# A change to a kernel

A Trainium2 kernel in raw Bass. Each change is traced through the code before it is run; then its result is given, and at the end why.

## The inputs

The reference program's inputs, by name, type and shape:

~~~text
x: float32 [2, 256, 512]
ctx_4096: float32 [2, 512, 512]
L0_attn_norm_w: float32 [512]
L0_attn_in_proj_w: float32 [18560, 512]
L0_attn_conv_w: float32 [10240, 4]
L0_attn_conv_b: float32 [10240]
L0_attn_dt_bias: float32 [128]
L0_attn_A_log: float32 [128]
L0_attn_Dp: float32 [128]
L0_attn_gnorm_w: float32 [8192]
L0_attn_out_proj_w: float32 [512, 8192]
L0_xattn_Wq: float32 [512, 512]
L0_xattn_Wk: float32 [512, 128]
L0_xattn_Wv: float32 [512, 128]
L0_xattn_Wo: float32 [512, 512]
L0_ffn_gate_w: float32 [513, 3]
L0_ffn_gate_b: float32 [3]
L0_ffn_w1: float32 [3, 512, 512]
L0_ffn_b1: float32 [3, 512]
L0_ffn_w2: float32 [3, 512, 512]
L0_ffn_b2: float32 [3, 512]
~~~

## The kernel

This version passes the check below. Parts that the changes do not touch are left out, as marked.

~~~python
from contextlib import ExitStack
import concourse.bass as bass
from concourse import mybir
ALU = mybir.AluOpType
ACT = mybir.ActivationFunctionType
AX = mybir.AxisListType
F32 = mybir.dt.float32
BF16 = mybir.dt.bfloat16
F32R = mybir.dt.float32r
P = 128
NB, SEQ, D = 2, 256, 512
T = NB * SEQ
TT = T // P
KD = D // P
HEADS, HD, GROUPS, NST = 128, 64, 8, 128
DIN = HEADS * HD
TILES = DIN // P
U = TILES // GROUPS
HG = HEADS // GROUPS
KC = 4
GCH = DIN // GROUPS
EPS = 1e-5
EB = SEQ
CS = 512
# ... lines 25 to 27 left out
KVW = KVH * AD
SCALE = AD ** -0.5
NE = 3
VIS = int(SEQ * 0.3)
# ... lines 32 to 37 stand in the diff
        x_acc = ctx.enter_context(nc.sbuf_tensor("x_acc", [P, TT, D], F32))
        early = EarlyInputs(nc, ctx)
        ssm_block(nc, A, x_acc, early)
        attention_ffn_block(nc, A, x_acc, early)
class EarlyInputs:
    def __init__(self, nc, ctx):
        self.space = ctx.enter_context(nc.sbuf_tensor("early_space", [P, HG * T], F32))
        self.loaded = ctx.enter_context(nc.semaphore("early_loaded"))
        at = 0
        def place(width):
            nonlocal at
            part = self.space[:, at:at + KD * width].rearrange("p (k o) -> p k o", k=KD)
            at += KD * width
            return part
        self.ctxT, self.wk, self.wv, self.wq = place(CT), place(KVW), place(KVW), place(D)
def ssm_block(nc, A, x_acc, early):
    acs_rows = nc.dram_tensor("acs_rows", [HEADS, T], F32).ap()
    exp_acs = nc.dram_tensor("exp_acs", [HEADS, NB, P], F32).ap()
    with ExitStack() as ctx:
        def sb(name, shape, dt=F32):
            return ctx.enter_context(nc.sbuf_tensor(name, shape, dt))
        def sem(name):
            return ctx.enter_context(nc.semaphore(name))
        def bank(name):
            return ctx.enter_context(nc.psum_tensor(name, [P, 512], F32))
        proj_ps = [bank("proj_ps0"), bank("proj_ps1")]
        tr_ps = bank("tr_ps")
        y_ps = bank("y_ps")
# ... lines 66 to 68 left out
        ones = sb("ones", [P, P])
        norm_w = sb("norm_w", [P, KD])
        conv_w = sb("conv_w", [P, TILES + 2 * GROUPS, KC])
        conv_b = sb("conv_b", [P, TILES + 2 * GROUPS])
        d_skip = sb("d_skip", [P, TILES])
        gnorm = sb("gnorm", [P, TILES])
        dt_bias = sb("dt_bias", [P, 1])
        a_log = sb("a_log", [P, 1])
        h_hi = sb("h_hi", [P, KD, T], F32R)
# ... lines 78 to 84 stand in the diff
        wo_raw = sb("wo_raw", [P, 2, 2, D])
        wo_hi = sb("wo_hi", [P, 2, D], F32R)
        wo_lo = sb("wo_lo", [P, 2, D], F32R)
        off_mat = sb("off_mat", [P, 2, 2, NB, P])
        bT = sb("bT", [P, T])
        cT = sb("cT", [P, T])
        cb = sb("cb", [P, T])
        cb_off = sb("cb_off", [P, NB, P])
        m_mat = sb("m_mat", [P, HG, T])
        conv_acc = sb("conv_acc", [P, 2, T])
        hid = sb("hid", [P, 2, T])
        gate = sb("gate", [P, 2, T])
        hc = sb("hc", [P, 2, TT, P])
        hcd = sb("hcd", [P, 2, NB, P])
        y_tmp = sb("y_tmp", [P, 2, T])
        y_hi = sb("y_hi", [P, 2, T], F32R)
        y_lo = sb("y_lo", [P, 2, T], F32R)
        sq = sb("sq", [P, T])
        sq_sum = sb("sq_sum", [P, T])
        mean_sq = sb("mean_sq", [P, TT])
        rstd_g = sb("rstd_g", [P, TT])
        minus_half = sb("minus_half", [P, 8])
# ... lines 107 to 122 left out
        dtT = m_mat[:, 11, :]
        acs = m_mat[:, 12, :]
        decT = m_mat[:, 14, 0:NB * P]
        eT = m_mat[:, 14, NB * P:2 * NB * P]
        aT = m_mat[:, 15, :]
        sq_junk = y_tmp[:, 0, :]
        w_dt = gate[:, 0, :].rearrange("p (k o) -> p k o", k=KD)
        hT = [conv_acc[:, 0, :], conv_acc[:, 1, :], hid[:, 0, :], hid[:, 1, :]]
        x_tok = wo_raw[:].rearrange("p a b d -> p (a b) d")
# ... lines 132 to 138 stand in the diff
        pe_step = sem("pe_step")
        proj_ready = sem("proj_ready"); exp_done = sem("exp_done")
        tap_done = sem("tap_done"); conv_step = sem("conv_step"); conv_done = sem("conv_done")
        hid_ready = sem("hid_ready"); gate_done = sem("gate_done")
        tr_ready = sem("tr_ready"); hc_done = sem("hc_done"); hcd_done = sem("hcd_done")
        cb_ready = sem("cb_ready"); cb_done = sem("cb_done"); m_done = sem("m_done")
        y_ready = sem("y_ready"); within_done = sem("within_done")
        y_hi_done = sem("y_hi_done"); y_lo_done = sem("y_lo_done"); gated = sem("gated"); sq_done = sem("sq_done")
        squared = sem("squared"); wo_hi_done = sem("wo_hi_done"); wo_lo_done = sem("wo_lo_done"); ss_ready = sem("ss_ready"); ms_done = sem("ms_done")
        rstd_ready = sem("rstd_ready"); out_step = sem("out_step"); out_ready = sem("out_ready"); out_added = sem("out_added")
        block = ctx.enter_context(nc.Block())
        HV = 2 * PAIRS
        def hid_half(u):
            return 2 + 2 * u
        def gate_half(u):
            return 3 + 2 * u
        @block.sync
        def _(sp):
# ... lines 157 to 183 left out
            sp.wait_ge(vec_step, V["acs"])
# ... lines 185 to 188 left out
            sp.wait_ge(vec_step, V["start"])
# ... lines 190 to 195 left out
            def refill_w(g, j):
                sp.wait_ge(w_lo_done, HV * g + 2 * (j - WR) + 2)
                load_w(g, j)
            def refill_wo(g, q):
                sp.wait_ge(wo_lo_done, U * g + 2 * (q - 2) + 2)
                load_wo(g, q)
            def refill_tile(g, u, last):
                sp.wait_ge(y_ready, U * g + u + 1)
                if not last or u < U - 2:
# ... lines 205 to 232 stand in the diff
            nc.gpsimd.memset(minus_half[:], -0.5).then_inc(pool_step, 1)
# ... lines 234 to 301 stand in the diff
        def _(act):
            act.wait_ge(s_x, 16)
            for t in range(TT):
# ... lines 305 to 310 left out
            act.wait_ge(vec_step, V["u"])
            nc.scalar.activation(dt_abs, dt_u, ACT.Abs).then_inc(act_step, 1)
            act.wait_ge(act_step, 6)
            nc.scalar.activation(dt_e, dt_abs, ACT.Exp, scale=-1.0).then_inc(act_step, 1)
            act.wait_ge(vec_step, V["acs"])
            for b in range(NB):
                last = acs[:, b * EB + P - 1:b * EB + P]
                nc.scalar.activation(decT[:, b * P:(b + 1) * P], acs[:, b * EB:b * EB + P], ACT.Exp, bias=last,
                                     scale=-1.0).then_inc(act_step, 1)
            nc.scalar.activation(eT.rearrange("p (b t) -> p b t", b=NB),
                                 acs.rearrange("p (b t) -> p b t", b=NB)[:, :, P:2 * P], ACT.Exp).then_inc(act_step, 1)
            act.wait_ge(s_chan, 4 * 16)
# ... lines 323 to 327 left out
            def split_hi(g, n):
                j = n // 2
                act.wait_ge(w_loaded[j % WR], 16 * (PAIRS // WR * g + j // WR + 1))
                act.wait_ge(proj_ready, HV * g + n + 1)
                nc.scalar.copy(w_hi[:, n % WR].rearrange("p k o -> p (k o)"),
                               w_raw[:, j % WR, n % 2].rearrange("p k o -> p (k o)")).then_inc(w_hi_done, 1)
            def tap(g, n, col, ps):
                act.wait_ge(proj_ready, HV * g + (hid_half(n - 2) if n >= 2 else n) + 1 + WR)
                act.wait_ge(hid_ready, (U + 2) * g + max(n - 1, 0) + 1)
                nc.scalar.activation(conv_acc[:, n % 2, :], ps[:], ACT.Identity, bias=conv_b[:, col],
                                     scale=conv_w[:, col, KC - 1]).then_inc(tap_done, 1)
            def tap_b(g):
                tap(g, 0, bass.ds(TILES + g, 1), proj_ps[0])
            def tap_c(g):
                tap(g, 1, bass.ds(TILES + GROUPS + g, 1), proj_ps[1])
            def tap_hid(g, u):
                tap(g, 2 + u, bass.ds(g * U + u, 1), proj_ps[0])
# ... lines 345 to 347 left out
            def silu_bc(g, n):
                silu(g, n, bT[:] if n == 0 else cT[:])
            def silu_hid(g, u):
                silu(g, 2 + u, hid[:, u % 2, :])
            def silu_gate(g, u):
                act.wait_ge(proj_ready, HV * g + gate_half(u) + 1 + WR)
                nc.scalar.activation(gate[:, u % 2, :], proj_ps[1][:], ACT.Silu).then_inc(gate_done, 1)
            def scale_wo(g, u):
                if u % 2 == 0:
                    act.wait_ge(wo_loaded[u // 2 % 2], 16 * (2 * g + u // 4 + 1))
                if u >= 2:
                    act.wait_ge(out_step, (U - 1) * g + u - 1)
                nc.scalar.activation(wo_hi[:, u % 2, :], wo_raw[:, u // 2 % 2, u % 2, :], ACT.Copy,
                                     scale=gnorm[:, bass.ds(g * U + u, 1)]).then_inc(wo_hi_done, 1)
            def high_y(g, u):
                act.wait_ge(gated, U * g + u + 1)
                if u >= 2:
                    act.wait_ge(out_step, (U - 1) * g + u - 1)
                nc.scalar.copy(y_hi[:, u % 2, :], y_tmp[:, u % 2, :]).then_inc(y_hi_done, 1)
            def square(g, u):
                act.wait_ge(gated, U * g + u + 1)
# ... lines 369 to 378 stand in the diff
                                     ).then_inc(exp_done, 1)
# ... lines 380 to 447 stand in the diff
            def step(ins, name=None, wait=True):
                n[0] += 1
                ins.then_inc(vec_step, 1)
                if name:
                    assert V[name] == n[0], (name, n[0])
                if wait:
                    dve.wait_ge(vec_step, n[0])
            step(nc.vector.memset(ones[:], 1.0))
# ... lines 456 to 478 left out
            step(nc.vector.scalar_tensor_tensor(dtT, dt_u, 0.0, dt_s, ALU.max, ALU.add), "dtT")
            dve.wait_ge(act_step, 5)
            step(nc.vector.tensor_scalar(a_neg[:], a_exp[:], -1.0, None, ALU.mult))
            step(nc.vector.tensor_scalar(aT, dtT, a_neg[:], None, ALU.mult))
            for c in range(TT):
                step(nc.vector.tensor_tensor_scan(acs[:, c * P:(c + 1) * P], ones[:], aT[:, c * P:(c + 1) * P],
                                                  0.0, ALU.mult, ALU.add), "acs" if c == TT - 1 else None)
            dve.wait_ge(pe_step, E["dt_tr"])
            step(nc.vector.tensor_copy(dt_tok[:], tr_ps[:].rearrange("p (c h) -> p c h", c=TT)))
# ... lines 488 to 494 stand in the diff
            nc.vector.memset(lead[:, 6:7], 0.0).then_inc(proj_ready, WR)
            nc.vector.memset(lead[:, 7:8], 0.0).then_inc(sq_done, 1)
            for k in range(KD):
                dve.wait_ge(h_split, k + 1)
                nc.vector.tensor_tensor(h_lo[:, k, :], hT[k], h_hi[:, k, :].bitcast(F32), ALU.subtract
                                        ).then_inc(h_low, 1)
            def split_lo(g, n):
                dve.wait_ge(w_hi_done, HV * g + n + 1)
                nc.vector.tensor_tensor(w_lo[:, n % WR].rearrange("p k o -> p (k o)"),
                                        w_raw[:, n // 2 % WR, n % 2].rearrange("p k o -> p (k o)"),
                                        w_hi[:, n % WR].rearrange("p k o -> p (k o)").bitcast(F32), ALU.subtract
                                        ).then_inc(w_lo_done, 1)
# ... lines 507 to 521 left out
            def conv_bc(g, n, between=None):
                conv(g, n, bass.ds(TILES + GROUPS * n + g, 1), proj_ps[n], between)
            def conv_hid(g, u, between=None):
                conv(g, 2 + u, bass.ds(g * U + u, 1), proj_ps[0], between)
            def to_tokens(g, u):
                dve.wait_ge(tr_ready, U * g + u + 1)
                nc.vector.tensor_tensor(
                    hc[:, u % 2].rearrange("p c (h d) -> p c h d", h=2),
# ... lines 530 to 535 stand in the diff
            def within(g, u):
                dve.wait_ge(y_ready, U * g + u + 1)
                if u >= 2:
                    dve.wait_ge(y_lo_done, U * g + u - 1 + 1)
                    dve.wait_ge(squared, U * g + u - 1)
                nc.vector.scalar_tensor_tensor(y_tmp[:, u % 2, :], hid[:, u % 2, :],
                                               d_skip[:, bass.ds(g * U + u, 1)], y_ps[:], ALU.mult, ALU.add
                                               ).then_inc(within_done, 1)
            def low_wo(g, u):
                dve.wait_ge(wo_hi_done, U * g + u + 1)
                nc.vector.scalar_tensor_tensor(wo_lo[:, u % 2, :], wo_raw[:, u // 2 % 2, u % 2, :],
                                               gnorm[:, bass.ds(g * U + u, 1)], wo_hi[:, u % 2, :].bitcast(F32),
                                               ALU.mult, ALU.subtract).then_inc(wo_lo_done, 1)
            def odd_dif(g, u):
                dve.wait_ge(row_loaded[u], 16 * g + 16)
                row = m_mat[:, 2 * u + 1, :].rearrange("p (c t) -> p c t", c=TT)
# ... lines 552 to 629 stand in the diff
            for t in range(TT):
                step(nc.vector.bn_aggr(mv[:, t, :], bn6[:, t, :]), wait=t == TT - 1)
            step(nc.vector.tensor_scalar(ss[:], mv[:, :, 1], EPS, None, ALU.add), "var")
            dve.wait_ge(pool_step, 3)
            for t in range(TT):
                step(nc.vector.tensor_scalar(x_acc[:, t, :], x_acc[:, t, :], mv[:, t, 0:1], rs[:, t:t + 1],
                                             ALU.subtract, ALU.mult), "ln" if t == TT - 1 else None, wait=False)
        @block.tensor
        def _(pe):
            pe.wait_ge(vec_step, V["xn"])
            pe.wait_ge(s_const, 5 * 16)
            for k in range(KD):
                if k >= 2:
                    pe.wait_ge(vec_step, V["hT%d" % (k - 2)])
# ... lines 644 to 647 left out
            pe.wait_ge(vec_step, V["hT%d" % (KD - 1)])
# ... lines 649 to 664 left out
            pe.wait_ge(vec_step, V["start"])
            pe.wait_ge(h_low, KD)
            pe.wait_ge(s_chan, 4 * 16)
            def project(g, n, ks=range(KD)):
                ps = proj_ps[n % 2]
                if 0 in ks:
                    pe.wait_ge(w_lo_done, HV * g + n + 1)
                    if n == 0:
                        pe.wait_ge(conv_done, (U + 2) * g + 1)
                    elif n == 1:
                        pe.wait_ge(gate_done, U * g + 1)
                    elif n == 3:
                        pe.wait_ge(conv_done, (U + 2) * g + 2 + 1)
                    elif n % 2:
                        pe.wait_ge(gate_done, U * g + (n - 3) // 2 + 1)
# ... lines 680 to 682 left out
                for k in ks:
                    for i, (w, h) in enumerate(((w_hi, h_hi), (w_hi, h_lo), (w_lo, h_hi))):
                        ins = nc.tensor.matmul(ps[:], w[:, n % WR, k, :], h[:, k, :], start=k == 0 and i == 0,
# ... lines 686 to 708 stand in the diff
                    ins = nc.tensor.transpose(tr_ps[:, cols], hid[:, u % 2, cols], ident[:])
                ins.then_inc(tr_ready, 1)
            def within(g, u):
                if u == 0:
                    pe.wait_ge(cb_done, 2 * g + 1)
                else:
                    pe.wait_ge(within_done, U * g + u)
                pe.wait_ge(hc_done, U * g + u + 1)
                pe.wait_ge(m_done, HG * g + 2 * u + 2)
                pe.wait_ge(off_mat_done, U * g + u + 1)
                pe.wait_ge(hcd_done, U * g + u + 1)
                for c in range(TT):
                    cols = slice(c * P, (c + 1) * P)
# ... lines 722 to 731 left out
            def out_proj(g, u):
                pe.wait_ge(wo_lo_done, U * g + u + 1)
                pe.wait_ge(y_lo_done, U * g + u + 1 + 1)
                for t in range(TT):
                    if u == 0:
                        pe.wait_ge(out_added, TT * g + t + 1)
                    for i, (y, w) in enumerate(((y_hi, wo_hi), (y_hi, wo_lo), (y_lo, wo_hi))):
                        ins = nc.tensor.matmul(out_ps[t][:], y[:, u % 2, t * P:(t + 1) * P], w[:, u % 2, :],
                                               start=u == 0 and i == 0, stop=u == U - 1 and i == 2)
                    if u == U - 1:
# ... lines 742 to 784 stand in the diff
    TERMS = ((0, 0), (0, 1), (1, 0), (1, 1), (0, 2), (2, 0))
    ROWS = len(TERMS) * AD
    with ExitStack() as ctx:
        def sb(name, shape, dt=F32):
            return ctx.enter_context(nc.sbuf_tensor(name, shape, dt))
        def sem(name):
            return ctx.enter_context(nc.semaphore(name))
# ... lines 792 to 794 left out
        odd_ps = ctx.enter_context(nc.psum_tensor("odd_ps", [P, 512], F32))
# ... lines 796 to 810 left out
        first = sb("first", [P, P])
# ... lines 812 to 834 left out
        minus_half = sb("minus_halfb", [P, 8])
# ... lines 836 to 857 left out
        ones_set = sem("ones_set"); halves_set = sem("halves_set")
# ... lines 859 to 919 left out
        def _(pool):
# ... lines 921 to 926 left out
            def split_max(kv):
# ... lines 928 to 931 left out
                at = 5 * kv
# ... lines 933 to 953 left out
        def _(act):
# ... lines 955 to 971 left out
            def exps(kv, n):
                act.wait_ge(sc_ready, 8 * kv + n + 1)
                nc.scalar.activation(probs[:, n % 2, :], sc_ps[n % 2][:].rearrange("p a k -> p (a k)"), ACT.Exp
                                     ).then_inc(probs_done, 1)
# ... lines 976 to 1006 left out
        def _(dve):
# ... lines 1008 to 1016 left out
            for b in range(NB):
                cols = slice(b * CS, (b + 1) * CS)
# ... lines 1019 to 1083 left out
            def layernorm(n, done):
                at = 9 * n
# ... lines 1086 to 1112 left out
            sums = odd_ps[:, 0:2 * NB].rearrange("p (b s) -> p b s", b=NB)
# ... lines 1114 to 1164 left out
        def _(pe):
# ... lines 1166 to 1227 left out
            def values(kv, s, n):
# ... lines 1229 to 1233 left out
                for h in range(REP):
                    at = h * SEQ
# ... lines 1236 to 1343 left out
V = {"ms": 2, "xn": 6, "x2": 7, "hT0": 8, "hT1": 9, "hT2": 10, "hT3": 11, "u": 12, "dtT": 26, "acs": 32,
     "start": 35, "var": 44, "ln": 48}
S = {"eT": 10}
# ... lines 1347 to 1408 left out
~~~

## The check

Each version is built for the chip and then run in the instruction-level simulator with its race detector on. The run must end, and the outputs must be finite and agree with the reference within bounds. A version can fail by a data race, a semaphore race, a deadlock, NaN or inf, wrong values, a read of memory that it has not written, or a refusal by the build. The simulator fills memory that was never written with NaN and refuses most reads of bytes that still belong to an earlier tile. The race detector takes semaphore waits and drains, with what follows from them, as order. Queue order serves between TensorE's matmuls and transposes, except in the row-tile case below; on another engine it does not order a compute instruction's write after an earlier compute instruction's read, whatever the distance. It also counts as data races, when nothing orders them, two engines on one PSUM bank and 32-partition quadrant, reads included; two matmuls from different row tiles of one tiling mode into one bank and quadrant; and two Pool instructions in which different Q7 cores both read or both write the same 16 partitions, the cores being counted from each operand's start partition. A wait on an engine's compute instruction covers its earlier compute instructions. Most reads of SBUF or PSUM bytes last written under another tensor's name are refused, padding included.

## Change 1, to the kernel above

~~~diff
--- before.py
+++ after.py
@@ -32,6 +32,19 @@
 SEL_B = 35
 RING = 3
 PAIRS = U + 1
+SLOTS = PAIRS
+ABS_AT = {5: (0,), 6: (1,), 7: (2,), 8: (3, 4), 1: (5,), 2: (6,), 3: (7,)}
+ODD_AT = {4: (0,), 5: (1,), 6: (2,), 7: (3, 4), 0: (5,), 1: (6,), 2: (7,)}
+EXP_AT = {0: (0, 1, 2, 3), 4: (4, 5, 6, 7)}
+class Slot:
+    def __init__(self, s, g, before=None, new=True):
+        self.s, self.g, self.before, self.new = s, g, before, new
+    def tile(self, k):
+        u = self.s - k
+        if u >= 0:
+            return (self.g, u) if self.new and u < U else None
+        u += SLOTS
+        return (self.before, u) if self.before is not None and u < U else None
 WR = 3
 def decoder_program(nc, A):
     with ExitStack() as ctx:
@@ -78,7 +91,7 @@
         h_lo = sb("h_lo", [P, KD, T], F32R)
         dt_tok = sb("dt_tok", [P, TT, HEADS])
         acs_tok = sb("acs_tok", [P, TT, HEADS])
-        dec_tok = sb("dec_tok", [P, NB, HEADS])
+        dtd_tok = sb("dtd_tok", [P, NB, HEADS])
         w_raw = sb("w_raw", [P, WR, 2, KD, P])
         w_hi = sb("w_hi", [P, WR, KD, P], F32R)
         w_lo = sb("w_lo", [P, WR, KD, P], F32R)
@@ -132,7 +145,7 @@
         h_split = sem("h_split"); h_low = sem("h_low"); s_const = sem("s_const"); s_chan = sem("s_chan"); s_x = sem("s_x"); s_wdt = sem("s_wdt")
         w_loaded = [sem(f"w_loaded{i}") for i in range(WR)]
         w_hi_done = sem("w_hi_done"); w_lo_done = sem("w_lo_done")
-        row_loaded = [sem(f"row_loaded{u}") for u in range(U)]; dif_even = sem("dif_even"); dif_odd = sem("dif_odd"); abs_done = sem("abs_done")
+        row_loaded = [sem(f"row_loaded{u}") for u in range(U)]; dif_odd = sem("dif_odd"); abs_done = sem("abs_done")
         e_loaded = [sem(f"e_loaded{i}") for i in range(2)]; off_mat_done = sem("off_mat_done"); wo_loaded = [sem(f"wo_loaded{i}") for i in range(2)]
         scratch_out = sem("scratch_out");
         act_step = sem("act_step"); vec_step = sem("vec_step"); pool_step = sem("pool_step")
@@ -205,28 +218,32 @@
                     load_e(g + (u + 2) // U, (u + 2) % U)
                 if not last:
                     load_rows(g + 1, u)
+            def slot(at, last=False):
+                s, g = at.s, at.g
+                if s + 4 < PAIRS:
+                    refill_w(g, s + 4)
+                elif not last:
+                    refill_w(g + 1, s + 4 - PAIRS)
+                if s in (4, 6):
+                    refill_wo(g, s // 2)
+                elif s == 8 and not last:
+                    refill_wo(g + 1, 0)
+                elif s == 1 and at.before is not None:
+                    refill_wo(g, 1)
+                if at.tile(3):
+                    refill_tile(*at.tile(3), last)
             refill_w(0, 3)
-            def group(g, last):
-                refill_w(g, 4)
-                refill_w(g, 5)
-                for u in range(U - 1):
-                    if u < 3:
-                        refill_w(g, u + 6)
-                    elif not last:
-                        refill_w(g + 1, u - 3)
-                    if u in (1, 3):
-                        refill_wo(g, 2 + u // 2)
-                    elif u == 5 and not last:
-                        refill_wo(g + 1, 0)
-                    refill_tile(g, u, last)
-                if not last:
-                    refill_tile(g, U - 1, last)
-                    refill_wo(g + 1, 1)
+            for s in range(3):
+                slot(Slot(s, 0))
             with sp.Fori(0, GROUPS - 1) as g:
-                group(g, False)
+                for s in range(3, SLOTS):
+                    slot(Slot(s, g))
+                for s in range(3):
+                    slot(Slot(s, g + 1, g))
             for name, dst in (("wk", early.wk), ("ctxT", early.ctxT), ("wv", early.wv), ("wq", early.wq)):
                 sp.dma_start(dst, A[name]).then_inc(early.loaded, 16)
-            group(GROUPS - 1, True)
+            for s in range(3, SLOTS):
+                slot(Slot(s, GROUPS - 1), True)
             sp.wait_ge(vec_step, V["ln"])
         @block.gpsimd
         def _(pool):
@@ -234,68 +251,55 @@
             pool.wait_ge(pool_step, 1)
             pool.wait_ge(vec_step, V["ms"])
             nc.gpsimd.tensor_tensor(rs[:], ss[:], minus_half[:, 0:TT], ALU.pow).then_inc(pool_step, 1)
-            def even_dif(g, u):
-                pool.wait_ge(row_loaded[u], 16 * g + 16)
-                row = m_mat[:, 2 * u, :].rearrange("p (c t) -> p c t", c=TT)
-                nc.gpsimd.tensor_tensor(row, row, acs_tok[:, :, bass.ds(g * HG + 2 * u, 1)].to_broadcast([P, TT, P]),
-                                        ALU.subtract).then_inc(dif_even, 1)
-            pool.wait_ge(vec_step, V["start"])
-            for u in range(4):
-                even_dif(0, u)
-            def group(g, last):
-                def off_matrix(u):
-                    pool.wait_ge(e_loaded[u % 2], 16 * (U // 2 * g + u // 2 + 1))
-                    if u == 0:
-                        pool.wait_ge(cb_done, 2 * g + 2)
-                    nc.gpsimd.tensor_tensor(off_mat[:, u % 2], off_mat[:, u % 2],
-                                            cb_off[:].unsqueeze(1).to_broadcast([P, 2, NB, P]), ALU.mult
-                                            ).then_inc(off_mat_done, 1)
-                def decay(u):
-                    pool.wait_ge(hc_done, U * g + u + 1)
-                    for hh in range(2):
-                        ins = nc.gpsimd.tensor_tensor(
-                            hcd[:, u % 2, :, hh * HD:(hh + 1) * HD], hc[:, u % 2, 0:TT:2, hh * HD:(hh + 1) * HD],
-                            dec_tok[:, :, bass.ds(g * HG + 2 * u + hh, 1)].to_broadcast([P, NB, HD]), ALU.mult)
-                    ins.then_inc(hcd_done, 1)
-                def gated_y(u):
-                    pool.wait_ge(within_done, U * g + u + 1)
-                    pool.wait_ge(gate_done, U * g + u + 1 + 1)
-                    nc.gpsimd.tensor_tensor(y_tmp[:, u % 2, :], y_tmp[:, u % 2, :], gate[:, u % 2, :],
-                                            ALU.mult).then_inc(gated, 1)
-                def low_y(u):
-                    pool.wait_ge(y_hi_done, U * g + u + 1)
-                    nc.gpsimd.tensor_tensor(y_lo[:, u % 2, :], y_tmp[:, u % 2, :], y_hi[:, u % 2, :].bitcast(F32),
-                                            ALU.subtract).then_inc(y_lo_done, 1)
-                def add_sq(u):
-                    pool.wait_ge(squared, U * g + u + 1)
-                    if u:
-                        pool.wait_ge(sq_done, U * g + u + 1)
-                        nc.gpsimd.tensor_tensor(sq_sum[:], sq_sum[:], sq[:], ALU.add).then_inc(sq_done, 1)
-                    else:
-                        nc.gpsimd.tensor_tensor(sq_sum[:].rearrange("p (c t) -> p c t", c=TT),
-                                                sq[:].rearrange("p (c t) -> p c t", c=TT),
-                                                ones[:].unsqueeze(1).to_broadcast([P, TT, P]), ALU.mult
-                                                ).then_inc(sq_done, 1)
-                for u in range(U):
-                    decay(u)
-                    if u:
-                        gated_y(u - 1)
-                        low_y(u - 1)
-                    off_matrix(u)
-                    if u:
-                        add_sq(u - 1)
-                    if u < U // 2:
-                        even_dif(g, u + U // 2)
-                    elif not last:
-                        even_dif(g + 1, u - U // 2)
-                gated_y(U - 1)
-                low_y(U - 1)
-                add_sq(U - 1)
-                pool.wait_ge(ms_done, g + 1 + 1)
-                nc.gpsimd.tensor_tensor(rstd_g[:], mean_sq[:], minus_half[:, 0:TT], ALU.pow).then_inc(rstd_ready, 1)
+            def off_matrix(g, u):
+                pool.wait_ge(e_loaded[u % 2], 16 * (U // 2 * g + u // 2 + 1))
+                if u == 0:
+                    pool.wait_ge(cb_done, 2 * g + 2)
+                nc.gpsimd.tensor_tensor(off_mat[:, u % 2], off_mat[:, u % 2],
+                                        cb_off[:].unsqueeze(1).to_broadcast([P, 2, NB, P]), ALU.mult
+                                        ).then_inc(off_mat_done, 1)
+            def gated_y(g, u):
+                pool.wait_ge(within_done, U * g + u + 1)
+                pool.wait_ge(gate_done, U * g + u + 1 + 1)
+                nc.gpsimd.tensor_tensor(y_tmp[:, u % 2, :], y_tmp[:, u % 2, :], gate[:, u % 2, :],
+                                        ALU.mult).then_inc(gated, 1)
+            def low_y(g, u):
+                pool.wait_ge(y_hi_done, U * g + u + 1)
+                nc.gpsimd.tensor_tensor(y_lo[:, u % 2, :], y_tmp[:, u % 2, :], y_hi[:, u % 2, :].bitcast(F32),
+                                        ALU.subtract).then_inc(y_lo_done, 1)
+            def add_sq(g, u):
+                pool.wait_ge(squared, U * g + u + 1)
+                if u:
+                    pool.wait_ge(sq_done, U * g + u + 1)
+                    nc.gpsimd.tensor_tensor(sq_sum[:], sq_sum[:], sq[:], ALU.add).then_inc(sq_done, 1)
+                else:
+                    nc.gpsimd.tensor_tensor(sq_sum[:].rearrange("p (c t) -> p c t", c=TT),
+                                            sq[:].rearrange("p (c t) -> p c t", c=TT),
+                                            ones[:].unsqueeze(1).to_broadcast([P, TT, P]), ALU.mult
+                                            ).then_inc(sq_done, 1)
+            def slot(at):
+                if at.tile(3):
+                    gated_y(*at.tile(3))
+                if at.tile(2):
+                    off_matrix(*at.tile(2))
+                if at.tile(3):
+                    low_y(*at.tile(3))
+                    add_sq(*at.tile(3))
+                if at.s == 2 and at.before is not None:
+                    pool.wait_ge(ms_done, at.before + 1 + 1)
+                    nc.gpsimd.tensor_tensor(rstd_g[:], mean_sq[:], minus_half[:, 0:TT], ALU.pow
+                                            ).then_inc(rstd_ready, 1)
+            for s in range(3):
+                slot(Slot(s, 0))
             with pool.Fori(0, GROUPS - 1) as g:
-                group(g, False)
-            group(GROUPS - 1, True)
+                for s in range(3, SLOTS):
+                    slot(Slot(s, g))
+                for s in range(3):
+                    slot(Slot(s, g + 1, g))
+            for s in range(3, SLOTS):
+                slot(Slot(s, GROUPS - 1))
+            for s in range(3):
+                slot(Slot(s, GROUPS, GROUPS - 1, False))
             pool.wait_ge(vec_step, V["var"])
             nc.gpsimd.tensor_tensor(rs[:], ss[:], minus_half[:, 0:TT], ALU.pow).then_inc(pool_step, 1)
         @block.scalar
@@ -369,10 +373,13 @@
                 act.wait_ge(sq_done, U * g + u + 1)
                 nc.scalar.activation(sq[:], y_tmp[:, u % 2, :], ACT.Square).then_inc(squared, 1)
             def magnitudes(g, u):
-                act.wait_ge(dif_even, U * g + u + 1)
+                act.wait_ge(row_loaded[u], 16 * g + 16)
+                for c in range(TT):
+                    cols = slice(c * P, (c + 1) * P)
+                    nc.scalar.activation(m_mat[:, 2 * u, cols], m_mat[:, 2 * u, cols], ACT.Abs, scale=-1.0,
+                                         bias=acs_tok[:, c, bass.ds(g * HG + 2 * u, 1)])
                 act.wait_ge(dif_odd, U * g + u + 1)
-                nc.scalar.activation(m_mat[:, 2 * u:2 * u + 2, :], m_mat[:, 2 * u:2 * u + 2, :], ACT.Abs
-                                     ).then_inc(abs_done, 1)
+                nc.scalar.activation(m_mat[:, 2 * u + 1, :], m_mat[:, 2 * u + 1, :], ACT.Abs).then_inc(abs_done, 1)
             def exps(g, u):
                 act.wait_ge(abs_done, U * g + u + 1)
                 nc.scalar.activation(m_mat[:, 2 * u:2 * u + 2, :], m_mat[:, 2 * u:2 * u + 2, :], ACT.Exp, scale=-1.0
@@ -380,68 +387,61 @@
             act.wait_ge(vec_step, V["start"])
             for n in range(WR):
                 split_hi(0, n)
-            for u in range(3):
+            def slot(at, early_rows=False, last=False):
+                s, g = at.s, at.g
+                one, three = at.tile(1), at.tile(3)
+                if at.new and s == 0:
+                    tap_b(g)
+                elif one:
+                    tap_hid(*one)
+                if at.new and not (last and 2 * s + 3 >= HV):
+                    split_hi(g, 2 * s + 3)
+                if at.new and s == 1:
+                    silu_bc(g, 1)
+                if three:
+                    high_y(*three)
+                    scale_wo(*three)
+                if at.new and s == 0:
+                    tap_c(g)
+                elif one:
+                    silu_gate(*one)
+                if at.new and not (last and 2 * s + 4 >= HV):
+                    split_hi(g, 2 * s + 4)
+                if at.new and s == 0:
+                    silu_bc(g, 0)
+                elif one:
+                    silu_hid(*one)
+                if three:
+                    square(*three)
+                if at.new:
+                    for u in ABS_AT.get(s, ()):
+                        if s < 4:
+                            magnitudes(g, u)
+                        elif not last:
+                            magnitudes(g + 1, u)
+                    if not early_rows:
+                        for u in EXP_AT.get(s, ()):
+                            exps(g, u)
+            slot(Slot(0, 0), True)
+            for u in range(2):
                 magnitudes(0, u)
-            exps(0, 0)
-            exps(0, 1)
-            tap_b(0)
-            split_hi(0, 3)
-            tap_c(0)
-            split_hi(0, 4)
-            silu_bc(0, 0)
-            tap_hid(0, 0)
-            split_hi(0, 5)
-            silu_bc(0, 1)
-            silu_gate(0, 0)
-            silu_hid(0, 0)
-            split_hi(0, 6)
-            def group(g, last):
-                for u in range(U - 1):
-                    if u:
-                        high_y(g, u - 1)
-                    tap_hid(g, u + 1)
-                    if 2 * u + 7 < HV or not last:
-                        split_hi(g, 2 * u + 7)
-                    scale_wo(g, u)
-                    silu_gate(g, u + 1)
-                    if 2 * u + 8 < HV or not last:
-                        split_hi(g, 2 * u + 8)
-                    silu_hid(g, u + 1)
-                    if u:
-                        square(g, u - 1)
-                    if u < 5:
-                        magnitudes(g, u + 3)
-                    elif not last:
-                        magnitudes(g + 1, u - 5)
-                    if u % 2:
-                        exps(g, u + 1)
-                        exps(g, u + 2)
-                high_y(g, U - 2)
-                if not last:
-                    tap_b(g + 1)
-                    split_hi(g, HV + 3)
-                scale_wo(g, U - 1)
-                if not last:
-                    tap_c(g + 1)
-                    split_hi(g, HV + 4)
-                square(g, U - 2)
-                if not last:
-                    silu_bc(g + 1, 0)
-                    magnitudes(g + 1, 2)
-                    exps(g + 1, 0)
-                    exps(g + 1, 1)
-                high_y(g, U - 1)
-                square(g, U - 1)
-                if not last:
-                    tap_hid(g + 1, 0)
-                    split_hi(g, HV + 5)
-                    silu_bc(g + 1, 1)
-                    silu_gate(g + 1, 0)
-                    silu_hid(g + 1, 0)
-                    split_hi(g, HV + 6)
+            for u in range(2):
+                exps(0, u)
+            for u in range(2, 5):
+                magnitudes(0, u)
+            slot(Slot(1, 0))
+            for u in range(2, 4):
+                exps(0, u)
+            slot(Slot(2, 0))
             with act.Fori(0, GROUPS - 1) as g:
-                group(g, False)
-            group(GROUPS - 1, True)
+                for s in range(3, SLOTS):
+                    slot(Slot(s, g))
+                for s in range(3):
+                    slot(Slot(s, g + 1, g))
+            for s in range(3, SLOTS):
+                slot(Slot(s, GROUPS - 1), last=True)
+            for s in range(3):
+                slot(Slot(s, GROUPS, GROUPS - 1, False))
         @block.vector
         def _(dve):
             n = [0]
@@ -488,7 +488,8 @@
             dve.wait_ge(pe_step, E["acs_tr"])
             step(nc.vector.tensor_copy(acs_tok[:], out_ps[0][:].rearrange("p (c h) -> p c h", c=TT)))
             dve.wait_ge(pe_step, E["dec_tr"])
-            step(nc.vector.tensor_copy(dec_tok[:], y_ps[:, 0:NB * P].rearrange("p (b h) -> p b h", b=NB)), "start")
+            step(nc.vector.tensor_tensor(dtd_tok[:], y_ps[:, 0:NB * P].rearrange("p (b h) -> p b h", b=NB),
+                                         dt_tok[:, 0:TT:2, :], ALU.mult), "start")
             nc.vector.memset(rstd_g[:], 0.0).then_inc(out_added, TT)
             for k, s in enumerate((conv_done, ms_done, y_lo_done)):
                 nc.vector.memset(lead[:, k:k + 1], 0.0).then_inc(s, 1)
@@ -530,6 +531,11 @@
                     tr_ps[:].rearrange("p (c h d) -> p c h d", c=TT, h=2),
                     dt_tok[:, :, bass.ds(g * HG + 2 * u, 2)].unsqueeze(3).to_broadcast([P, TT, 2, HD]),
                     ALU.mult).then_inc(hc_done, 1)
+                nc.vector.tensor_tensor(
+                    hcd[:, u % 2].rearrange("p b (h d) -> p b h d", h=2),
+                    tr_ps[:].rearrange("p (c h d) -> p c h d", c=TT, h=2)[:, 0:TT:2],
+                    dtd_tok[:, :, bass.ds(g * HG + 2 * u, 2)].unsqueeze(3).to_broadcast([P, NB, 2, HD]),
+                    ALU.mult).then_inc(hcd_done, 1)
             def mix_head(g, h):
                 dve.wait_ge(exp_done, U * g + h // 2 + 1)
                 nc.vector.tensor_tensor(m_mat[:, h, :], m_mat[:, h, :], cb[:], ALU.mult).then_inc(m_done, 1)
@@ -552,78 +558,84 @@
                 nc.vector.tensor_tensor(row, row,
                                         acs_tok[:, :, bass.ds(g * HG + 2 * u + 1, 1)].to_broadcast([P, TT, P]),
                                         ALU.subtract).then_inc(dif_odd, 1)
-            for first in range(WR):
-                split_lo(0, first)
-            for u in range(U // 2):
-                odd_dif(0, u)
-            dve.wait_ge(s_chan, 4 * 16)
-            conv_bc(0, 0)
-            split_lo(0, 3)
-            conv_bc(0, 1)
-            split_lo(0, 4)
-            conv_hid(0, 0)
-            split_lo(0, 5)
-            split_lo(0, 6)
             def pair_terms(g):
                 dve.wait_ge(cb_ready, 2 * g + 1)
                 nc.vector.tensor_tensor(cb[:].rearrange("p (c t) -> p c t", c=TT),
                                         y_ps[:].rearrange("p (c t) -> p c t", c=TT),
                                         causal[:].unsqueeze(1).to_broadcast([P, TT, P]), ALU.mult
                                         ).then_inc(cb_done, 1)
+            def off_terms(g):
                 dve.wait_ge(cb_ready, 2 * g + 2)
-                nc.vector.tensor_copy(cb_off[:], tr_ps[:, 0:NB * P].rearrange("p (b t) -> p b t", b=NB)
+                nc.vector.tensor_copy(cb_off[:], tr_ps[:, NB * P:2 * NB * P].rearrange("p (b t) -> p b t", b=NB)
                                       ).then_inc(cb_done, 1)
-                to_tokens(g, 0)
-                dve.wait_ge(cb_done, 2 * g + 1)
-            pair_terms(0)
-            def group(g, last):
-                for u in range(U - 1):
-                    if u:
-                        within(g, u - 1)
-                    mix_head(g, 2 * u)
-                    mix_head(g, 2 * u + 1)
-                    conv_hid(g, u + 1)
-                    if 2 * u + 7 < HV or not last:
-                        split_lo(g, 2 * u + 7)
-                    if 2 * u + 8 < HV or not last:
-                        split_lo(g, 2 * u + 8)
-                    low_wo(g, u)
-                    to_tokens(g, u + 1)
-                    if u < U // 2:
-                        odd_dif(g, u + U // 2)
-                    elif not last:
-                        odd_dif(g + 1, u - U // 2)
-                within(g, U - 2)
-                mix_head(g, HG - 2)
-                mix_head(g, HG - 1)
-                if not last:
-                    conv_bc(g + 1, 0)
-                    split_lo(g, HV + 3)
-                low_wo(g, U - 1)
-                if not last:
-                    conv_bc(g + 1, 1)
-                    split_lo(g, HV + 4)
-                    odd_dif(g + 1, U // 2 - 1)
-                within(g, U - 1)
-                if not last:
-                    conv_hid(g + 1, 0)
-                dve.wait_ge(ss_ready, g + 1)
+            def mean(g, new):
+                if new:
+                    dve.wait_ge(cb_ready, 2 * g + 4)
+                else:
+                    dve.wait_ge(ss_ready, 1)
                 nc.vector.tensor_scalar(mean_sq[:], tr_ps[:, 0:TT], 1.0 / GCH, EPS, ALU.mult, ALU.add
                                         ).then_inc(ms_done, 1)
-                if not last:
-                    split_lo(g, HV + 5)
+            def add_out(g):
                 dve.wait_ge(rstd_ready, g + 1)
                 for t in range(TT):
                     dve.wait_ge(out_ready, TT * g + t + 1)
                     dve.wait_ge(out_added, TT * g + t + 1)
                     nc.vector.scalar_tensor_tensor(x_acc[:, t, :], out_ps[t][:], rstd_g[:, t:t + 1], x_acc[:, t, :],
                                                    ALU.mult, ALU.add).then_inc(out_added, 1)
-                if not last:
-                    split_lo(g, HV + 6)
-                    pair_terms(g + 1)
+            def slot(at, last=False):
+                s, g = at.s, at.g
+                one, two, three = at.tile(1), at.tile(2), at.tile(3)
+                if three:
+                    within(*three)
+                if at.new and s == 2:
+                    pair_terms(g)
+                    dve.wait_ge(cb_done, 2 * g + 1)
+                if two:
+                    mix_head(two[0], 2 * two[1])
+                    mix_head(two[0], 2 * two[1] + 1)
+                if s == 2 and at.before is not None:
+                    mean(at.before, at.new)
+                if at.new and s == 2:
+                    off_terms(g)
+                if at.new and s == 0:
+                    conv_bc(g, 0)
+                elif one:
+                    conv_hid(*one)
+                if at.new and not (last and 2 * s + 3 >= HV):
+                    split_lo(g, 2 * s + 3)
+                if at.new and s == 0:
+                    conv_bc(g, 1)
+                if at.new and not (last and 2 * s + 4 >= HV):
+                    split_lo(g, 2 * s + 4)
+                if three:
+                    low_wo(*three)
+                if one:
+                    to_tokens(*one)
+                if s == 2 and at.before is not None:
+                    add_out(at.before)
+                if at.new:
+                    for u in ODD_AT.get(s, ()):
+                        if s < 4:
+                            odd_dif(g, u)
+                        elif not last:
+                            odd_dif(g + 1, u)
+            for first in range(WR):
+                split_lo(0, first)
+            dve.wait_ge(s_chan, 4 * 16)
+            for u in range(5):
+                odd_dif(0, u)
+            slot(Slot(0, 0))
+            slot(Slot(1, 0))
+            slot(Slot(2, 0))
             with dve.Fori(0, GROUPS - 1) as g:
-                group(g, False)
-            group(GROUPS - 1, True)
+                for s in range(3, SLOTS):
+                    slot(Slot(s, g))
+                for s in range(3):
+                    slot(Slot(s, g + 1, g))
+            for s in range(3, SLOTS):
+                slot(Slot(s, GROUPS - 1), True)
+            for s in range(3):
+                slot(Slot(s, GROUPS, GROUPS - 1, False))
             dve.wait_ge(out_added, TT * (GROUPS + 1))
             for t in range(TT):
                 step(nc.vector.bn_stats(bn6[:, t, :], x_acc[:, t, :]), wait=t == TT - 1)
@@ -686,23 +698,30 @@
                                                stop=k == KD - 1 and i == 2)
                 if KD - 1 in ks:
                     ins.then_inc(proj_ready, 1)
-            def cbs(g):
+            def pair_products(g, before):
                 pe.wait_ge(hid_ready, (U + 2) * g + 2 + 1)
+                if before is not None:
+                    pe.wait_ge(within_done, U * before + U)
                 for c in range(TT):
                     cols = slice(c * P, (c + 1) * P)
                     ins = nc.tensor.matmul(y_ps[:, cols], bT[:, cols], cT[:, cols], start=True, stop=True)
                 ins.then_inc(cb_ready, 1)
-                pe.wait_ge(ms_done, g + 1)
+            def off_products(g):
+                pe.wait_ge(hcd_done, U * g + 1)
                 for b in range(NB):
                     early_s, late_t = slice(b * EB, b * EB + P), slice(b * EB + P, (b + 1) * EB)
-                    ins = nc.tensor.matmul(tr_ps[:, b * P:(b + 1) * P], bT[:, early_s], cT[:, late_t],
+                    ins = nc.tensor.matmul(tr_ps[:, (NB + b) * P:(NB + b + 1) * P], bT[:, early_s], cT[:, late_t],
                                            start=True, stop=True)
                 ins.then_inc(cb_ready, 1)
-            def transposes(g, u):
-                if u == 0:
+            def transposes(g, u, before):
+                if u:
+                    pe.wait_ge(hcd_done, U * g + u)
+                elif before is not None:
+                    pe.wait_ge(hcd_done, U * before + U)
+                if u == 1:
                     pe.wait_ge(cb_done, 2 * g + 2)
-                else:
-                    pe.wait_ge(hc_done, U * g + u)
+                    if before is not None:
+                        pe.wait_ge(ms_done, before + 1 + 1)
                 pe.wait_ge(hid_ready, (U + 2) * g + 3 + u + 1)
                 for c in range(TT):
                     cols = slice(c * P, (c + 1) * P)
@@ -742,43 +761,43 @@
                         ins.then_inc(out_ready, 1)
                 if u < U - 1:
                     ins.then_inc(out_step, 1)
-            def sums(g):
-                pe.wait_ge(hc_done, U * g + U)
+            def sums(g, more):
+                pe.wait_ge(hcd_done, U * g + U)
                 pe.wait_ge(sq_done, U * g + U + 1)
                 for t in range(TT):
                     ins = nc.tensor.matmul(tr_ps[:, t:t + 1], sq_sum[:, t * P:(t + 1) * P], ones[:, 0:1],
                                            start=True, stop=True)
-                ins.then_inc(ss_ready, 1)
-            project(0, 0)
-            project(0, 1)
-            project(0, hid_half(0))
-            project(0, gate_half(0))
-            cbs(0)
-            transposes(0, 0)
-            def group(g, last):
-                for u in range(U - 1):
-                    project(g, hid_half(u + 1))
-                    project(g, gate_half(u + 1))
-                    if u:
-                        out_proj(g, u - 1)
-                    transposes(g, u + 1)
-                    within(g, u)
-                if not last:
-                    project(g + 1, 0)
-                    project(g + 1, 1)
-                out_proj(g, U - 2)
-                within(g, U - 1)
-                if not last:
-                    project(g + 1, hid_half(0))
-                    project(g + 1, gate_half(0))
-                sums(g)
-                out_proj(g, U - 1)
-                if not last:
-                    cbs(g + 1)
-                    transposes(g + 1, 0)
+                if not more:
+                    ins.then_inc(ss_ready, 1)
+            def slot(at):
+                s, g = at.s, at.g
+                if at.new:
+                    project(g, 2 * s)
+                if s == 2 and at.before is not None:
+                    sums(at.before, at.new)
+                if at.new and s == 2:
+                    off_products(g)
+                if at.new:
+                    project(g, 2 * s + 1)
+                if at.tile(4):
+                    out_proj(*at.tile(4))
+                if at.tile(1):
+                    transposes(*at.tile(1), at.before)
+                if at.new and s == 1:
+                    pair_products(g, at.before)
+                if at.tile(2):
+                    within(*at.tile(2))
+            for s in range(3):
+                slot(Slot(s, 0))
             with pe.Fori(0, GROUPS - 1) as g:
-                group(g, False)
-            group(GROUPS - 1, True)
+                for s in range(3, SLOTS):
+                    slot(Slot(s, g))
+                for s in range(3):
+                    slot(Slot(s, g + 1, g))
+            for s in range(3, SLOTS):
+                slot(Slot(s, GROUPS - 1))
+            for s in range(3):
+                slot(Slot(s, GROUPS, GROUPS - 1, False))
 def attention_ffn_block(nc, A, x_acc, early):
     k_parts_d = nc.dram_tensor("k_parts_d", [3, KVW, CT], BF16).ap()
     q_parts_d = nc.dram_tensor("q_parts_d", [3, D, T], BF16).ap()
~~~

### Trace

1. Hunks in order.
- Constants: SLOTS = PAIRS = 9 (U = 8); ABS_AT, ODD_AT, EXP_AT; class `Slot`.
- dec_tok becomes dtd_tok, same shape.
- dif_even semaphore removed.
- SP: refills (w_raw, wo_raw, m_mat rows, off_mat) regrouped by slot.
- Pool: `even_dif` and `decay` removed; off_matrix, gated_y, low_y, add_sq and the rstd pow regrouped.
- ACT `magnitudes`: Abs with scale and bias on even rows of m_mat.
- ACT slots: taps, splits, silu, high_y, square, exps.
- DVE start: dtd_tok from y_ps and dt_tok.
- DVE to_tokens: a second op writes hcd and increments hcd_done.
- DVE slots: pair_terms, off_terms, mean, add_out; cb_off now from tr_ps columns 256 to 511.
- PE: cbs becomes pair_products and off_products; transposes wait on hcd_done; `sums` gains `more`; the schedule becomes slots.

2. `Slot.tile`, by hand. k=1: s=0 gives u=8, None; s=1 gives 0; s=8 gives 7. k=2: s=0 gives (before,7), s=1 None, s=2 (g,0). k=3: s=0 and 1 give (before,6) and (before,7), s=2 None, s=3 (g,0). k=4: s=0,1,2 give before's 5,6,7; s=3 gives u=8, None; s=4 gives 0. Every tile is met once, and the tail `Slot(s, GROUPS, GROUPS - 1, False)` drains tiles 5 to 7.

3. New operands. `magnitudes` computes |−row + acs|, equal to |row − acs|; the bias is a [P,1] slice, which ACT takes as a per-partition pointer. The even half needs only row_loaded, which replaces dif_even. `exps` waits for abs_done, raised by the last ACT instruction of the tile, which covers the four Abs before it. dtd_tok has one PSUM input (y_ps) and one SBUF input (dt_tok), legal on VectorE. dt_tok was copied earlier under a step wait. hcd = tr × dt × dec equals the old product hc × dec. These close.

4. Double buffers. Does silu_gate(s−1) overwrite gate still used by gated_y(s−3)? In the ACT slot `high_y(*three)` stands before silu_gate and waits `gated, U * g + u + 1`, so that multiply has ended. Does silu_hid(s−1) overwrite hid read by DVE within(s−3)? within is first in the DVE slot, before conv_hid(s−1), whose conv_done count is later. The exact wait inside `silu` is left out. At the boundary, hid[0] of tile 6 is read in slot 0 and rewritten in slot 1; hid[1] of tile 7 is read in slot 1 and rewritten in slot 2.

5. y_ps. PE within(before,7) runs in slot 0, DVE within(before,7) reads in slot 1, and pair_products in slot 1 waits `within_done, U * before + U`. With before=0 that is 8, the eighth read. Then within(1,0) in slot 2 waits cb_done 2g+1 = 3, raised by pair_terms after its read. This bank closes.

6. tr_ps is now used by three producers across the boundary. Take before=0, g=1. PE order:
- slot 1: project(1,2), project(1,3), out_proj(0,6), transposes(1,0), pair_products(1,0);
- slot 2: project(1,4), sums(0,True), off_products(1), project(1,5), out_proj(0,7), transposes(1,1), within(1,0).

transposes(1,0) waits hcd_done ≥ 8, then writes all 512 columns of tr_ps. DVE to_tokens(1,0) reads them in DVE slot 1 with two ops; its second raises hcd_done to 9.

7. What does `sums` wait for before it writes `tr_ps[:, t:t + 1]`? `pe.wait_ge(hcd_done, U * g + U)` with g = before = 0 asks for 8. That value was already needed by transposes(1,0), so it says nothing of to_tokens(1,0), which makes 9. The wait for 9 is `pe.wait_ge(hcd_done, U * g + 1)` with g=1, in off_products, placed after sums. In the removed schedule sums came before transposes(g+1,0), so the same count sufficed there.

8. Does another wait order to_tokens(1,0) before sums? The candidates between transposes(1,0) and sums:
- pair_products waits hid_ready 13 and within_done 8; DVE within(0,7) is the first op of DVE slot 1, ahead of to_tokens.
- project(1,4) waits `w_lo_done, HV * g + n + 1`, 18+5 = 23, raised by split_lo(1,4) in DVE slot 0. Its proj_ps[0] wait is in lines left out; the last user of that bank is hid tile 0, whose conv_hid(1,0) precedes to_tokens on DVE. The next conv, conv_hid(1,1), consumes project(1,4) itself, so a wait on it there could not end.
- sums waits `sq_done, U * g + U + 1` = 9, from Pool add_sq(0,7).

9. The sq_done chain is followed back. add_sq(0,7) waits squared 8, from ACT square(0,7) in slot 1. Pool before it: gated_y(0,7) (within_done 8, gate_done 9) and low_y(0,7) (y_hi_done 8). ACT before it in slot 1: tap_hid(1,0), split_hi(1,5), silu_bc(1,1), high_y(0,7), scale_wo(0,7), silu_gate(1,0), split_hi(1,6), silu_hid(1,0). split_hi(1,6) needs proj_ready 25, which with the seed of 3 is reached by project(1,3). silu_hid(1,0) needs the conv of hid tile 0, before to_tokens on DVE. scale_wo feeds low_wo(0,7), which also precedes to_tokens. SP refills hang on w_lo_done, wo_lo_done and y_ready, none raised by to_tokens(1,0) this early. None reaches hcd_done 9 or hc_done 9.

10. So the write of sums(0) to tr_ps columns 0 to 3 and the reads of `tr_ps[:]` by to_tokens(1,0) are unordered. They share one bank and all four quadrants, and the columns themselves overlap. The Trainium skill's PSUM page states that a TensorE write and a VectorE read of one bank and quadrant at once is a collision that the hardware does not arbitrate. PE order puts the transpose before sums, but gives nothing about the DVE read. project(1,4) in between makes a long gap in time, but no order.

11. Could a deadlock come first? DVE slot 2: pair_terms needs pair_products, from slot 1. mean waits `cb_ready, 2 * g + 4`, 4 for before=0, which off_products(1) raises; it needs hcd_done 9 from DVE slot 1. Then off_terms raises cb_done 4, conv_hid(1,1) follows project(1,4), and transposes(1,1) has cb_done 4 and ms_done 2. add_out needs out_proj(0,7), before transposes(1,1) on PE, and rstd_ready; Pool slot 2 reaches the pow after off_matrix(1,0), which needs cb_done 4. No cycle.

12. The rest of tr_ps. mean reads columns 0 to 3 after cb_ready 4, which covers sums, PE matmuls completing in order. off_products writes columns 256 to 511 after hcd_done 9. transposes(1,1) waits cb_done 4 and ms_done 2, so both readers have ended. In the tail `sums(7, False)` follows no new transpose, so its count of 64 is right there. The fault is only where `more` is true, seven times.

13. Forecast: the schedule itself proceeds and the arithmetic is unchanged, but at the first group boundary sums(0) writes the tr_ps bank with no wait on to_tokens(1,0). This lacks order on every schedule, so the race detector is expected to report a data race on PSUM before any value is compared. A wait hidden in the omitted lines of `project` is the remaining doubt, and step 8 makes it unlikely.

Verdict before the run: it fails with a data race (chance of passing: 8 in 100).

### Result

The version failed with a data race.

~~~text
PsumBankConflict: PSUM bank conflict (core 0): PE WRITE(tr_ps) and the earlier DVE READ(tr_ps) both use PSUM bank 2, partitions 0-31, and nothing orders them: the earlier instruction is DVE instruction #175 and engine PE is only synchronized with DVE instructions through #170.
Prior Instruction I-2453 : DVE TensorTensor out=[dt.float32@hcd_set:[[512, 128], [1, 256]]] in=[dt.float32@tr_ps_set:[[512, 128], [256, 2], [1, 128]], dt.float32@dtd_tok_set:R[DVE_tmp_2454][[256, 128], [128, 2], [1, 2], [0, 64]]] op=AluOpType.mult  update:S[hcd_done]++1
Current Instruction I-3543 :  PE Matmult wait:S[sq_done]>=R[PE_tmp_3540] out=[dt.float32@tr_ps_set:[[512, 128], [1, 1]]] in=[dt.float32@ones_set:[[128, 128], [1, 1]], dt.float32@sq_sum_set:[[512, 128], [1, 128]]] start_tensor_calc=True stop_tensor_calc=True tile_size=(128, 128) tile_position=(0, 0) 
~~~

## Trying a fix

Steps 7 and 10 found it: `I-3543`, the one-column matmul of `sums`, is the PE write; `I-2453`, DVE #175, is the hcd multiply of `to_tokens(1, 0)`, past PE's #170. While `more` holds, `sums` must wait for one count more of `hcd_done`; the drain's count stays.

~~~diff
--- before.py
+++ after.py
@@ -763,5 +763,5 @@
                     ins.then_inc(out_step, 1)
             def sums(g, more):
-                pe.wait_ge(hcd_done, U * g + U)
+                pe.wait_ge(hcd_done, U * g + U + (1 if more else 0))
                 pe.wait_ge(sq_done, U * g + U + 1)
                 for t in range(TT):
~~~

With before=0 the wait becomes 9, raised by the second read of `tr_ps` in `to_tokens(1, 0)`, and a wait on it covers the first. No new deadlock is expected: the transpose it needs precedes `sums` on PE, and `off_products` already asks for the same count one step later. The drain still asks for 64. The remaining risk is a second fault hidden by this one, perhaps in left-out waits of `conv`, `silu` or `project`. Chance of passing: 85 in 100.

The patched version passed the check.

The run confirms that the added count orders `sums` behind both reads of `to_tokens` and that the schedule still ends; the patched version was not run on a chip. The patch cures the fault and keeps the change whole. It gives up only the chance for `sums` to run ahead of those reads, and `off_products` right behind it asks for the same count.

## Why change 1 failed

The rule that decides the case, that two engines on one PSUM bank and quadrant need an order, is in the check and the message. The Trainium skill's PSUM page says the hardware does not arbitrate such a collision, and columns 0 to 3 also hold unread transposes, so a chip would be exposed if the two met or if `sums` wrote first; no version was run on a chip.

Before the change, `sums(g)` preceded `transposes(g + 1, 0)`, so the old group's count, then on hc_done, covered every earlier reader of the bank.

The trace in hindsight. The forecast before the run was right, and steps 7 and 10 decided it. Of the bank and quadrants that step 10 named, the message reports bank 2, partitions 0-31. Step 8 leaned on left-out lines of `project` for its proj_ps[0] wait, and step 4 left the wait inside `silu` open. The message settles the first doubt for this pair. The patched version's pass in the simulator shows that step 4's buffers raise no complaint there and that step 11's schedule ends with the added count too.

To carry over. When a software-pipelined schedule moves a PSUM writer behind a newly started tile of the next group, recount its semaphore wait against the last reader now ahead of it, and see whether the waits already met, through any semaphore, order the writer behind that reader.
